# A change to a kernel

A Trainium2 kernel in raw Bass. Each change is traced through the code before it is run; then its result is given, and at the end why.

## The inputs

From the reference program:

~~~python
kernel_name = 'mk_adj_preln_d2_adj_r2_4ba3f4'
_drawn_inputs = setup_inputs
def setup_inputs(seed: int=0):
    np.random.seed(seed)
    _w = jnp.asarray
    def _rec_inputs():
        import jax
        import jax.numpy as jnp
        _gk = jax.random.key(seed)
        x = -0.0005207 + 1.001 * jax.random.normal(jax.random.fold_in(_gk, 1), (4096, 128), jnp.float32)
        _a = jax.random.bernoulli(jax.random.fold_in(_gk, 2), 0.000488281, (4096, 4096))
        adj = _a.astype(jnp.int32)
        return (x, adj)
    x, adj = _rec_inputs()
    def _L0_gnn_setup():
        import jax, jax.numpy as jnp
        import numpy as np
        N, IN_DIM, OUT_DIM = (4096, 128, 128)
        NEG_INF = -1000000000.0
        key = jax.random.key(seed)
        k1, k2, k3, k4 = jax.random.split(key, 4)
        X = jax.random.normal(k1, (N, IN_DIM), dtype=jnp.float32)
        A = jax.random.randint(k2, (N, N), 0, 2).astype(jnp.int32)
        W_fc = jax.random.normal(k3, (IN_DIM, OUT_DIM), dtype=jnp.float32) * (1.0 / np.sqrt(IN_DIM))
        b_fc = jnp.zeros((OUT_DIM,), dtype=jnp.float32)
        w_att = jax.random.normal(k4, (2 * OUT_DIM,), dtype=jnp.float32) * (1.0 / np.sqrt(2 * OUT_DIM))
        b_att = jnp.zeros((), dtype=jnp.float32)
        return {'X': X, 'A': A, 'W_fc': W_fc, 'b_fc': b_fc, 'w_att': w_att, 'b_att': b_att}
    _L0_gnn_all = _L0_gnn_setup()
    _L0_gnn_in = {k: v for k, v in _L0_gnn_all.items() if k in ('W_fc', 'b_fc', 'w_att', 'b_att')}
    del _L0_gnn_all
    def _L1_gnn_setup():
        import jax, jax.numpy as jnp
        import numpy as np
        NUM_HEADS = 4
        ALPHA = 0.2
        NEG_INF = -9000000000000000.0
        LN_EPS = 1e-05
        key = jax.random.key(seed)
        k_x, k_adj, k_W, k_a, k_g, k_b = jax.random.split(key, 6)
        N, Fin, Fout = (2048, 128, 128)
        head_dim = Fout // NUM_HEADS
        x = jax.random.normal(k_x, (N, Fin), dtype=jnp.float32)
        adj = jax.random.randint(k_adj, (N, N), 0, 2, dtype=jnp.int32)
        lim_W = 1.414 * np.sqrt(6.0 / (Fin + Fout))
        W = jax.random.uniform(k_W, (Fin, Fout), jnp.float32, -lim_W, lim_W)
        lim_a = 1.414 * np.sqrt(6.0 / (2 * head_dim + 1))
        a = jax.random.uniform(k_a, (2 * head_dim, 1), jnp.float32, -lim_a, lim_a)
        gamma = jax.random.normal(k_g, (Fout,), dtype=jnp.float32) * 0.1 + 1.0
        beta = jax.random.normal(k_b, (Fout,), dtype=jnp.float32) * 0.1
        return {'x': x, 'adj': adj, 'W': W, 'a': a, 'gamma': gamma, 'beta': beta}
    _L1_gnn_all = _L1_gnn_setup()
    _L1_gnn_in = {k: v for k, v in _L1_gnn_all.items() if k in ('W', 'a', 'gamma', 'beta')}
    del _L1_gnn_all
    return {'x': x, 'adj': adj, 'L0_gnn_W_fc': _L0_gnn_in['W_fc'], 'L0_gnn_b_fc': _L0_gnn_in['b_fc'], 'L0_gnn_w_att': _L0_gnn_in['w_att'], 'L0_gnn_b_att': _L0_gnn_in['b_att'], 'L1_gnn_W': _L1_gnn_in['W'], 'L1_gnn_a': _L1_gnn_in['a'], 'L1_gnn_gamma': _L1_gnn_in['gamma'], 'L1_gnn_beta': _L1_gnn_in['beta']}
def setup_inputs(seed=0):
    import zlib
    import numpy as np
    out = dict(_drawn_inputs(seed))
    spreads = {'L0_gnn_b_fc': (0.0, 0.1)}
    factors = {}
    for name, (base, spread) in spreads.items():
        noise = np.random.default_rng([zlib.crc32(name.encode()), seed]).standard_normal(out[name].shape)
        drawn = base * np.exp(spread * noise) if base else spread * noise
        out[name] = jnp.asarray(drawn.astype(out[name].dtype))
    for name, factor in factors.items():
        out[name] = (out[name] * factor).astype(out[name].dtype)
    return out
~~~

## The kernel

This version passes the check below. Parts that the changes do not touch are left out, as marked.

~~~python
import concourse.bass as bass
from concourse import mybir
from contextlib import ExitStack
def gnn_two_layers(nc, x, adj, w_fc, b_fc, w_att, b_att, w1, a1, gamma, beta, out):
    f32 = mybir.dt.float32
    bf16 = mybir.dt.bfloat16
    f16 = mybir.dt.float16
    f8 = mybir.dt.float8e4
    i32 = mybir.dt.int32
    u32 = mybir.dt.uint32
    u16 = mybir.dt.uint16
    i8 = mybir.dt.int8
# ... lines 13 to 16 left out
    N, D = x.shape
    P = 128
    NB = N // P
    NT = NB // 2
    HEADS = 4
    DH = D // HEADS
    C0 = D + 1
    W0 = 3 * C0 + 1
    C1 = DH + 1
# ... lines 26 to 34 left out
    BANK = 512
    x_v = x.rearrange("(t m p) d -> m t (p d)", m=P, p=2)
    out_v = out.rearrange("(t m p) d -> m t (p d)", m=P, p=2)
# ... lines 38 to 41 left out
    with ctx:
        def sb(name, shape, dt):
            return ctx.enter_context(nc.sbuf_tensor(name, shape, dt))
        def sem(name):
            return ctx.enter_context(nc.semaphore(name))
# ... lines 47 to 71 left out
        arena_b = sb("arena_b", [P, V0_BYTES + GB * DH * 4], u8)
# ... lines 73 to 77 left out
        a1_row = part(arena_b, 20224, [2 * DH], f32)
        ROW_ATT, ROW_FC, ROW_BETA, ROW_A1, ROW_B = 0, 2 * D, 3 * D, 4 * D, 4 * D + 2 * DH
        weight_rows = part(arena_a, 36864, [640], f32)[0:1, :]
        by_att = [part(arena_b, 20480 + n * 1024, [2, D], f32) for n in range(2)]
        by_a1 = part(arena_b, 22528, [2, HEADS, DH], f32)
# ... lines 83 to 88 left out
        v1 = part(arena_b, 0, [GROUPS, 3, C1], bf16)
        v1_bytes = GROUPS * W1 * 2
        res_bytes = GB * 2 * C1 * 4
        res = part(arena_b, v1_bytes, [GB, 2, C1], f32)
        xb = part(arena_b, V0_BYTES, [2, 2, D], f32)
        units = [arena_a[:, 16384 + n * 4096:16384 + (n + 1) * 4096] for n in range(6)]
        at_b = v1_bytes + res_bytes
        units += [arena_b[:, at_b + n * 4096:at_b + (n + 1) * 4096] for n in range(RING - 6)]
        unit_i8 = [v.bitcast(i8).rearrange("p (i b) -> p i b", b=2) for v in units]
        unit_u16 = [v.bitcast(u16) for v in units]
        unit_u32 = [v.bitcast(u32) for v in units]
        unit_f8 = [v.bitcast(f8).rearrange("p (i b) -> p i b", b=2) for v in units]
        arena_d = sb("arena_d", [P, 2 * E0 * 4], u8)
        wx0 = part(arena_d, 0, [E0], f32)
        bias0 = part(arena_d, E0 * 4, [E0], f32)
        ac = part(arena_d, 0, [HEADS, 2, NB], f32)
        spare = sb("spare", [P, 2 * P + E1 + D], f32)
        ident, ones = spare[:, 0:P], spare[:, P:2 * P]
        wx1, hsum0 = spare[:, 2 * P:2 * P + E1], spare[:, 2 * P + E1:2 * P + E1 + D]
        lone_rows = spare[:, 0:GB * DH].rearrange("p (n c) -> p n c", c=DH)
        ident_h = sb("ident_h", [P, P], f16)
        hsum1 = sb("hsum1", [P, HEADS, C1], f32)
        late = sb("late", [P, 2 * QB * C1], f32)
        gam, bet = late[:, 0:D], late[:, D:2 * D]
        agg = late[:, 2 * D:2 * D + 2 * C0].rearrange("p (k c) -> p k c", k=2)
        cent_hT = sb("cent_hT", [P, 2 * QB * C1], f32)
        cent = cent_hT[:, 0:2 * D].rearrange("p (k d) -> p k d", k=2)
        hT = cent_hT[:, 2 * D:4 * D].rearrange("p (k d) -> p k d", k=2)
        prods = [v.rearrange("p (j b c) -> p j b c", b=2, c=C1) for v in (late[:, :], cent_hT[:, :])]
        stats = sb("stats", [P, 2, 6], f32)
        mv = sb("mv", [P, NB, 2], f32)
        std = sb("std", [P, NB], f32)
        rstd = sb("rstd", [P, NB], f32)
        bd = sb("bd", [P, HEADS, NB, 2], f32)
        nsj = sb("nsj", [P, HEADS, NB], f32)
        lone = sb("lone", [P, NB], f32)
        fac = sb("fac", [P, NB], f32)
        wj = sb("wj", [P, NB], f32)
        small = sb("small", [P, 16], f32)
        columns = sb("columns", [P, 8], f32)
        eps, neg_half, max_neg, batt = [columns[:, k:k + 1] for k in range(4)]
# ... lines 130 to 136 stand in the diff
        si_flat = [part(arena_d, 4 * D, [HEADS * GB], f32),
                   agg[:, :, :].rearrange("p k c -> p (k c)")[:, 0:HEADS * GB]]
        siT = [part(arena_d, 0, [P], f32)[0:HEADS * GB, :], hsum0[0:HEADS * GB, :]]
        ps = ctx.enter_context(nc.psum_tensor("ps", [P, 8 * BANK], f32))
        ps_words = [ps[:, k * BANK:(k + 1) * BANK].bitcast(f16) for k in range(2)]
        ps_codes = [ps[:, k * BANK:(k + 1) * BANK].bitcast(u16) for k in range(2)]
        ps_l0 = [[ps[:, (2 + 2 * u + k) * BANK:(2 + 2 * u + k) * BANK + W0] for k in range(2)]
                 for u in range(2)]
        ps_l0_pair = [ps[:, (2 + 2 * u) * BANK:(4 + 2 * u) * BANK].rearrange("p (k c) -> p k c", k=2)
                      for u in range(2)]
        ps_t = ps[:, 6 * BANK:6 * BANK + 2 * D].rearrange("p (k c) -> p k c", k=2)
        ps_p = ps[:, 7 * BANK:7 * BANK + 2 * E1].rearrange("p (k c) -> p k c", k=2)
        ps_t2 = [ps_t, ps[:, 4 * BANK:4 * BANK + 2 * D].rearrange("p (k c) -> p k c", k=2)]
        ps_p2 = [ps_p, ps[:, 5 * BANK:5 * BANK + 2 * E1].rearrange("p (k c) -> p k c", k=2)]
        hT2 = [hT[:, :, :], cent[:, :, :]]
        ps_si = [ps[0:HEADS * GB, at:at + P] for at in (6 * BANK + 2 * D, 2 * BANK)]
        ps_rows = [ps[:, 2 * BANK:2 * BANK + 4 * D], ps[:, 3 * BANK:3 * BANK + 2 * DH + 1]]
        ps_colsum = ps[:, 6 * BANK + P:6 * BANK + P + D]
        ps_acc = ps[:, :].rearrange("p (b c) -> p b c", c=BANK)
        waits_passed = sem("waits_passed")
        X_LOADS = 4
# ... lines 158 to 199 left out
        x1_made = sem("x1_made")
# ... lines 201 to 212 left out
        bexp_in = sem("bexp_in")
# ... lines 214 to 216 left out
        exps_made = sem("exps_made")
# ... lines 218 to 227 left out
        q_used = sem("q_used")
        rest_used = sem("rest_used")
        bank_done = sem("bank_done")
        bank_read = sem("bank_read")
# ... lines 232 to 254 left out
        o_norm = sem("o_norm")
        o_gam = sem("o_gam")
        o_gam_dve = sem("o_gam_dve")
        o_made = sem("o_made")
        o_made_dve = sem("o_made_dve")
        o_out = sem("o_out")
        NU = NT
        BANKS = 8
# ... lines 263 to 270 left out
        OG = 4
        NOG = NB // OG
        FIRST_GROUPS, POOL_GROUPS, VECTOR_GROUPS, SHARED_GROUPS = (0, 1, 2), (3,), (4,), (5, 6, 7)
# ... lines 274 to 285 left out
        def mean_variance(dve, raw, done, first, count, steps):
# ... lines 287 to 290 left out
            nc.vector.tensor_tensor(total, even, odd, ALU.add).then_inc(done, 1)
            nc.vector.tensor_tensor(var, raw[:, :, 2], raw[:, :, 5], ALU.add).then_inc(done, 1)
            dve.wait_ge(done, steps + 3)
            nc.vector.tensor_scalar(mean, total, 0.5, None, ALU.mult).then_inc(done, 1)
            nc.vector.tensor_tensor(gap2, gap, gap, ALU.mult).then_inc(done, 1)
            nc.vector.tensor_scalar(var, var, 1.0 / D, None, ALU.mult).then_inc(done, 1)
            dve.wait_ge(done, steps + 6)
            nc.vector.scalar_tensor_tensor(out=var, in0=gap2, scalar=0.25, in1=var,
                                           op0=ALU.mult, op1=ALU.add).then_inc(done, 1)
# ... lines 300 to 321 left out
        def v1_quarter(q, js=slice(0, QB)):
# ... lines 323 to 325 left out
        def v1_product(eng, waiter, h, q):
            prod4, _, _ = v1_quarter(q)
            js = slice(q * QB, (q + 1) * QB)
# ... lines 329 to 331 left out
            bd_h = bd[:, h, js, :]
            eng.tensor_copy(prod4[:, :, :, DH], bd_h)
            rows = hx[:, js, h * DH:(h + 1) * DH]
            eng.tensor_tensor(prod4[:, :, :, 0:DH], rows.unsqueeze(2).to_broadcast([P, QB, 2, DH]),
                              bd_h.unsqueeze(3).to_broadcast([P, QB, 2, DH]), ALU.mult)\
# ... lines 337 to 345 left out
        def v1_high(act, h, q):
            _, prod, dst = v1_quarter(q)
            act.wait_ge(v1_prod, h * NQ + q + 1)
            if h > 0:
                act.wait_ge(rest_used, (h - 1) * (2 * NU) + NU + (q + 1) * (QB // 2) + 2)
# ... lines 351 to 355 left out
        def o_rows(n):
            return hx[:, n * OG:(n + 1) * OG, 0:D]
        def o_x1_rows(n):
            return o_x1_half[n // (NOG // 2)][:, n % (NOG // 2) * OG:(n % (NOG // 2) + 1) * OG, :]
        block = ctx.enter_context(nc.Block())
        @block.sync
        def _(sp):
            for n in range(X_LOADS):
                ts = slice(n * NT // X_LOADS, (n + 1) * NT // X_LOADS)
                sp.dma_start(xin.rearrange("p (t q) d -> p t (q d)", q=2)[:, ts], x_v[:, ts]).then_inc(x_in[n], 16)
            def masks_read(t, q):
                if q == 0:
                    sp.wait_ge(masked_act, t)
                else:
                    at = DVE_Q.index(q)
                    sp.wait_ge(masked, t * len(DVE_Q) + at + 1 - len(DVE_Q))
            def body(t):
                for q in range(4):
                    if not isinstance(t, int) or t > 0:
                        masks_read(t, q)
                    sp.dma_start(stage[q], adj_v[t, q // 2][:, (q % 2) * HALF:(q % 2 + 1) * HALF])\
                      .then_inc(adj_in[q], 16)
            sp.wait_ge(w_in, 16 * 6)
# ... lines 379 to 381 left out
            with sp.Fori(2, NT // 2) as half:
                body(half * 2)
                body(half * 2 + 1)
            si_v = si_dram.rearrange("(g h b) m -> h g (b m)", h=HEADS, g=2)
            def rows(h, g):
                sp.dma_start(srow[g], si_v[h, g].partition_broadcast(P)).then_inc(srow_in[g], 16)
            def first_rows(g):
                masks_read(NT, g)
                sp.wait_ge(siT_made, g + 1)
                n = HEADS * GB
                sp.dma_start(si_dram[g * n:(g + 1) * n], siT[g]).then_inc(si_out[g], 16)
                sp.wait_ge(si_out[g], 16)
# ... lines 394 to 396 left out
            def row_free(w):
                sp.wait_ge(cmp_act, (w + 1) * NU)
                sp.wait_ge(cmp_dve, w * DVE_CMPS + len(units_of(w)))
                sp.wait_ge(rest_used, w * NU + NU - 2 + 2)
            for w in range(2, 2 * HEADS):
                row_free(w - 2)
                rows(w // 2, w % 2)
            sp.wait_ge(v1_made, HEADS * NQ)
            sp.dma_start(gam, gamma.partition_broadcast(P)).then_inc(gb_in, 16)
            for u in range(2):
                sp.wait_ge(x1_stored[u], 16 * (NT // 2))
            for g in range(2):
                row_free(2 * HEADS - 2 + g)
                sp.dma_start(o_x1_half[g].rearrange("p (t q) d -> p t (q d)", q=2),
                             x1_dram[:, g * (GB // 2):(g + 1) * (GB // 2)]).then_inc(o_x1[g], 16)
            def store(n):
                sp.dma_start(out_v[:, n * (OG // 2):(n + 1) * (OG // 2)],
                             o_x1_rows(n).rearrange("m (t p) d -> m t (p d)", p=2)).then_inc(o_out, 16)
            for n in FIRST_GROUPS:
                sp.wait_ge(o_made_dve, n + 1)
                store(n)
# ... lines 418 to 427 stand in the diff
            nc.gpsimd.memset(ident_h[:, :], 0.0).then_inc(zeros, 1)
            nc.gpsimd.memset(ones[:, :], 1.0).then_inc(consts, 1)
            nc.gpsimd.memset(eps[:, :], EPS).then_inc(consts, 1)
            nc.gpsimd.memset(neg_half[:, :], -0.5).then_inc(consts, 1)
            pool.wait_ge(zeros, 2)
            for m in (ident, ident_h):
                nc.gpsimd.affine_select(out=m[:, :], in_=m[:, :], compare_op=ALU.not_equal, fill=1.0,
                                        base=0, pattern=[[-1, P]], channel_multiplier=1).then_inc(consts, 1)
            nc.gpsimd.memset(pair_sum[:, :, :], 0.0).then_inc(pair_steps, 1)
            def keep_rows(s):
                v = s % 2
                pool.wait_ge(cent_made, NT + s + 1)
                nc.gpsimd.tensor_tensor(xb[:, v], xb[:, v], bet[:, :].unsqueeze(1).to_broadcast([P, 2, D]), ALU.add)\
                    .then_inc(x1_beta, 1)
                pool.wait_ge(x1_beta, s + 1)
                pool.dma_start(x1_dram[:, s], flat(xb[:, v])).then_inc(x1_stored[v], 16)
                if s + 2 < NT:
                    pool.wait_ge(x1_stored[v], 16 * (s // 2 + 1))
                    pool.dma_start(flat(xb[:, v]), x_v[:, s + 2]).then_inc(xb_in[v], 16)
            pool.wait_ge(rows_made, 5)
            for s in range(2):
                pool.dma_start(flat(xb[:, s]), x_v[:, s]).then_inc(xb_in[s], 16)
            for t in range(NT):
                pool.wait_ge(h0_made, t + 1)
                pool.wait_ge(pair_steps, t + 1)
                nc.gpsimd.tensor_tensor(pair_sum[:, :, :], pair_sum[:, :, :], hx[:, 2 * t:2 * t + 2, 0:D], ALU.add)\
                    .then_inc(pair_steps, 1)
            pool.wait_ge(colsum_read, 1)
            nc.gpsimd.memset(colsum[:, :], 0.0).then_inc(colsum_steps, 1)
            pool.wait_ge(colsum_steps, 1)
# ... lines 458 to 463 stand in the diff
                    pool.wait_ge(colsum_steps, B + 2)
            def add_adjacency(h, g, n):
                u = (2 * h + g) * NU + n
                pool.wait_ge(q_used, u + 3)
                pool.dma_start(unit_u16[slot(u)], adj_word[:, n, g * HALF:(g + 1) * HALF],
                               accum_op=ALU.add).then_inc(rest_in[slot(u)], 16)
            def summing(h, g):
                pool.wait_ge(bank_read, (2 * h + g + 1) * BANKS + 1)
            def rows_for_lone(h, g):
                if h + g > 0:
                    pool.wait_ge(head_out, 2 * h + g)
                nc.gpsimd.tensor_tensor(lone_rows, lone[:, g * GB:(g + 1) * GB].unsqueeze(2).to_broadcast([P, GB, DH]),
                                        hsum1[:, h:h + 1, 0:DH].to_broadcast([P, GB, DH]), ALU.mult)\
                    .then_inc(lone_made, 1)
            for h in range(HEADS):
                for g in range(2):
                    for n in range(NU):
                        if n not in FLIPPED:
                            add_adjacency(h, g, n)
                    summing(h, g)
# ... lines 484 to 491 left out
            pool.wait_ge(bank_read, 2 * HEADS * BANKS + 1)
            for k, n in enumerate(POOL_GROUPS):
                pool.wait_ge(o_norm, n + 1)
                nc.gpsimd.tensor_tensor(o_rows(n), o_rows(n), gam[:, :].unsqueeze(1).to_broadcast([P, OG, D]),
                                        ALU.mult).then_inc(o_gam, 1)
                pool.wait_ge(o_gam, k + 1)
                nc.gpsimd.tensor_tensor(o_x1_rows(n), o_rows(n), o_x1_rows(n), ALU.add).then_inc(o_made, 1)
        @block.scalar
        def _(act):
            act.dma_start(wx0[:, 0:D], w_fc).then_inc(w_in, 16)
            for at, n, vector in ((ROW_ATT, 2 * D, w_att), (ROW_FC, D, b_fc), (ROW_BETA, D, beta),
                                  (ROW_A1, 2 * DH, a1.rearrange("n o -> (n o)")), (ROW_B, 1, b_att)):
# ... lines 504 to 521 left out
            for to, of in ((att_row, ps_rows[0][:, 0:2 * D]), (bias0[:, 0:D], ps_rows[0][:, 2 * D:3 * D]),
                           (bet, ps_rows[0][:, 3 * D:4 * D]), (a1_row, ps_rows[1][:, 0:2 * DH]),
                           (batt, ps_rows[1][:, 2 * DH:2 * DH + 1])):
# ... lines 525 to 534 left out
            for t in range(NT):
                if t < NT // 2:
                    for B in (NT + 2 * t, NT + 2 * t + 1):
                        last = nc.scalar.activation(xin[:, B, :], xin[:, B, :], ACT.Relu,
                                                    bias=neg_mean[:, B:B + 1])
# ... lines 540 to 550 left out
            def cast_high(c):
                js = slice(c * CH, (c + 1) * CH)
                act.wait_ge(v0_scaled, c + 1)
                nc.scalar.activation(v0_parts[:, js, 0, :], hx[:, js, 0:C0], ACT.Copy).then_inc(v0_high, 1)
            def cast_middle(c):
                js = slice(c * CH, (c + 1) * CH)
# ... lines 557 to 600 left out
            def deviation(g):
                blk = slice(g * GB, (g + 1) * GB)
# ... lines 603 to 608 left out
            def compare_unit(h, g, n):
                u = (2 * h + g) * NU + n
                if user_before(u) is not None:
                    act.wait_ge(rest_used, user_before(u) + 3)
# ... lines 613 to 620 left out
            for half in range(2, NT // 2 - 1):
                body(half * 2, 0, True, True)
                body(half * 2 + 1, 1, True, True)
# ... lines 624 to 633 left out
                act.wait_ge(rstd_made, s + 1)
                for k in range(2):
                    nc.scalar.activation(row(hx, 2 * s + k), ps_p[:, k, :], ACT.Copy,
                                         scale=rstd[:, 2 * (s % 2) + k:2 * (s % 2) + k + 1]).then_inc(h1_made, 1)
            deviation0(NT - 3)
            act.wait_ge(q_made, 2)
            act.wait_ge(srow_in[0], 16)
            act.wait_ge(masked, NT * len(DVE_Q))
            compare_unit(0, 0, 0)
            turned_rows(NT - 3)
            deviation0(NT - 2)
            compare_unit(0, 0, 1)
            compare_unit(0, 0, 2)
            projected_rows(NT - 3)
            turned_rows(NT - 2)
            projected_rows(NT - 2)
            compare_unit(0, 0, 3)
            deviation0(NT - 1)
            turned_rows(NT - 1)
            nc.scalar.activation(columns[:, 6:7], eps[:, :], ACT.Exp).then_inc(exp_table, 1)
            projected_rows(NT - 1)
# ... lines 655 to 661 stand in the diff
            compare_block(0, 0, 4, 1).then_inc(cmp_act, 1)
            act.wait_ge(si_out[0], 16)
            act.wait_ge(aexp_in, 2)
            for k, t_k in enumerate((t_b, t_c)):
                nc.scalar.activation(ac[:, :, k, :], t_k, ACT.Exp).then_inc(exps_made, 1)
            act.wait_ge(nsj_late, 1)
            for h in range(HEADS):
                for g in range(2):
                    if h + g > 0:
                        act.wait_ge(srow_in[g], h * 16 + 16)
                    for jj in range(PAIRS):
                        at = (2 * h + g) * PAIRS + jj
                        if at * 2 > EARLY:
                            compare_unit(h, g, 2 * jj)
                        if at in EARLY_MIDDLES:
                            v1_middle(act, *V1_MIDDLES[at])
                        if at * 2 + 1 > EARLY:
                            compare_unit(h, g, 2 * jj + 1)
                        if at in V1_MIDDLES and at not in EARLY_MIDDLES:
                            v1_middle(act, *V1_MIDDLES[at])
                        if at in V1_HIGHS:
                            v1_high(act, *V1_HIGHS[at])
            def normalise(g, groups):
# ... lines 685 to 690 stand in the diff
            deviation(0)
            normalise(0, FIRST_GROUPS + POOL_GROUPS)
            deviation(1)
            normalise(1, SHARED_GROUPS)
        @block.vector
        def _(dve):
            for b in range(NB):
                if b % (NB // X_LOADS) == 0:
                    dve.wait_ge(x_in[b // (NB // X_LOADS)], 16)
                nc.vector.bn_stats(raw0[:, b, :], xin[:, b, :]).then_inc(stats_made, 1)
            dve.wait_ge(stats_made, NB)
            mean_variance(dve, raw0, aggr_made, 0, NB, 0)
            dve.wait_ge(aggr_made, 7)
            nc.vector.tensor_scalar(neg_mean, mv[:, :, 0], -1.0, None, ALU.mult).then_inc(neg_mean_made, 1)
            def centre(t):
                for B in (2 * t, 2 * t + 1):
                    last = nc.vector.tensor_scalar(xin[:, B, :], xin[:, B, :], mv[:, B, 0:1], 0.0,
                                                   ALU.subtract, ALU.max)
                last.then_inc(cent_made, 2)
            centre(0)
            dve.wait_ge(w_in, 16 * 6)
            dve.wait_ge(rows_made, 5)
            att = att_row.rearrange("p (k d) -> p k d", k=2)
            nc.vector.tensor_tensor(by_att[0], wx0[:, 0:D].unsqueeze(1).to_broadcast([P, 2, D]), att, ALU.mult)\
# ... lines 715 to 717 left out
            nc.vector.tensor_reduce(wx0[:, D:E0], by_att[0], AX, ALU.add).then_inc(wx_made, 1)
            for t in range(2, NT // 2):
                centre(t)
            nc.vector.tensor_tensor(by_att[1], bias0[:, 0:D].unsqueeze(1).to_broadcast([P, 2, D]), att, ALU.mult)\
                .then_inc(wx_products, 1)
            dve.wait_ge(wx_products, 2)
            nc.vector.tensor_reduce(bias0[:, D:E0], by_att[1], AX, ALU.add).then_inc(bias_made, 1)
# ... lines 725 to 728 left out
            def compare(t, q):
# ... lines 730 to 732 left out
                nc.vector.tensor_scalar(mask[q], stage[q], 0.0, -0.5, ALU.is_gt, ALU.add, saturate=False).then_inc(masked, 1)
            def scaled(t, u):
                dve.wait_ge(proj_done, t + 1)
                for k in range(2):
                    last = nc.vector.scalar_tensor_tensor(
                        out=row(hx, t * 2 + k, slice(0, E0)), in0=ps_p2[u][:, k, 0:E0],
                        scalar=rstd[:, bass.ds(t * 2 + k, 1)], in1=bias0[:, :], op0=ALU.mult, op1=ALU.add)
                last.then_inc(h0_made, 1)
            first_block = {1: 1, 3: 2, 5: 3}
            def score_weights():
                dve.wait_ge(w1_in, 16)
                nc.vector.tensor_tensor(
                    by_a1, wx1[:, 0:D].rearrange("p (h d) -> p h d", d=DH).unsqueeze(1).to_broadcast([P, 2, HEADS, DH]),
                    a1_row.rearrange("p (k d) -> p k d", k=2).unsqueeze(2).to_broadcast([P, 2, HEADS, DH]),
                    ALU.mult).then_inc(wx_products, 1)
                dve.wait_ge(wx_products, 3)
                nc.vector.tensor_reduce(wx1[:, D:E1].rearrange("p (k h) -> p k h", k=2), by_a1, AX, ALU.add)\
# ... lines 750 to 758 left out
            nc.vector.tensor_scalar(fac[:, :], hx[:, :, D], batt[:, :], None, ALU.add).then_inc(fac_steps, 1)
            dve.wait_ge(max_row, 1)
            nc.vector.reduce_max(small[0:1, 2:3], ps[0:1, 5 * BANK:5 * BANK + P], AX).then_inc(max_one, 1)
            dve.wait_ge(max_all, 1)
            nc.vector.tensor_scalar(max_neg[:, :], ps[:, 7 * BANK:7 * BANK + 1], -1.0, None, ALU.mult)\
# ... lines 764 to 774 left out
            def scale_rows(c):
                js = slice(c * CH, (c + 1) * CH)
                dve.wait_ge(pair_steps, 1 + (c + 1) * (CH // 2))
                nc.vector.tensor_tensor(hx[:, js, 0:C0], hx[:, js, 0:C0],
                                        wj[:, js].unsqueeze(2).to_broadcast([P, CH, C0]), ALU.mult)\
                    .then_inc(v0_scaled, 1)
            def take_high(c):
                js = slice(c * CH, (c + 1) * CH)
# ... lines 783 to 785 left out
            def make_low(c):
                js = slice(c * CH, (c + 1) * CH)
# ... lines 788 to 807 left out
            def compare_second(h, g, jj, k):
                u = h * (2 * NU) + g * NU + jj * 2 + k
                if user_before(u) is not None:
                    dve.wait_ge(rest_used, user_before(u) + 3)
                j = jj * 4 + 2 * k + 1
                nc.vector.tensor_scalar(unit_i8[slot(u)][:, :, 1], srow[g], nsj[:, h, j:j + 1],
                                        float(ONE), ALU.is_gt, ALU.mult).then_inc(cmp_dve, 1)
# ... lines 815 to 822 left out
            def take(t, u, has0, has2, has3, half):
                s, v = t - 2, 1 - u
                two = bass.ds(t * 2 - 4, 2)
                def made(k):
                    dve.wait_ge(epi, t * EPI + (k - 2 * EPI))
                def step_sum():
                    dve.wait_ge(l0_done, t * 2 - 2)
                    nc.vector.tensor_reduce(
                        agg[:, :, :], ps_l0_pair[u][:, :, 0:3 * C0].rearrange("p k (s c) -> p k c s", s=3),
                        AX, ALU.add).then_inc(epi, 1)
                    nc.vector.tensor_scalar(lone[:, two], ps_l0_pair[u][:, :, W0 - 1], 0.0, None, ALU.is_equal)\
                        .then_inc(l0_read, 1)
                def step_weight():
                    made(1)
                    nc.vector.tensor_tensor(small[:, 0:2], agg[:, :, D], fac[:, two], ALU.mult).then_inc(epi, 1)
                def step_count():
                    made(2)
                    dve.wait_ge(l0_read, t - 1)
                    nc.vector.scalar_tensor_tensor(out=small[:, 2:4], in0=lone[:, two], scalar=float(N),
                                                   in1=small[:, 0:2], op0=ALU.mult, op1=ALU.add)\
                        .then_inc(epi, 1)
                def step_reciprocal():
                    made(3)
                    nc.vector.reciprocal(small[:, 4:6], small[:, 2:4]).then_inc(epi, 1)
                def step_factors():
                    made(4)
                    nc.vector.tensor_tensor(small[:, 6:8], fac[:, two], small[:, 4:6], ALU.mult)
                    nc.vector.tensor_tensor(small[:, 8:10], lone[:, two], small[:, 4:6], ALU.mult)\
                        .then_inc(epi, 1)
                def step_rows():
                    made(5)
                    dve.wait_ge(xb_in[u], half * 16)
                    for k in range(2):
                        last = nc.vector.scalar_tensor_tensor(
                            out=xb[:, u, k, :], in0=agg[:, k, 0:D], scalar=small[:, 6 + k:7 + k],
                            in1=xb[:, u, k, :], op0=ALU.mult, op1=ALU.add)
                    last.then_inc(epi, 1)
                def step_lone_rows():
                    made(6)
                    for k in range(2):
                        last = nc.vector.scalar_tensor_tensor(
                            out=xb[:, u, k, :], in0=hsum0[:, :], scalar=small[:, 8 + k:9 + k],
                            in1=xb[:, u, k, :], op0=ALU.mult, op1=ALU.add)
                    last.then_inc(x1_made, 1)
                def step_statistics():
                    dve.wait_ge(x1_made, t - 1)
# ... lines 869 to 920 left out
            def thresholds(blocks):
                return nc.vector.tensor_scalar(nsj[:, :, blocks], sj[:, :, blocks], -1.0, None, ALU.mult)
            for half in range(2, NT // 2):
                take(half * 2, 0, True, True, True, half)
                if half == NT // 2 - 2:
                    flatten_si(0)
                    thresholds(slice(0, GB)).then_inc(q_made, 2)
                take(half * 2 + 1, 1, True, True, True, half)
            take(NT, 0, False, True, True, NT // 2)
            dve.wait_ge(q_made, 2)
            dve.wait_ge(srow_in[0], 16)
            dve.wait_ge(masked, NT * len(DVE_Q))
            compare_second(0, 0, 0, 1)
            keep_near(0, 0, 0, 0)
            keep_near(0, 0, 0, 1)
            take(NT + 1, 1, False, True, True, NT // 2)
            take(NT + 2, 0, False, False, True, NT // 2 + 1)
            keep_near(0, 0, 1, 0)
            compare_second(0, 0, 1, 1)
            dve.wait_ge(h1_made, 2 * NT)
            nc.vector.reduce_max(max4[:, :], sj, AX).then_inc(tr_max, 1)
            flatten_si(1)
            dve.wait_ge(tr_pe, 1)
            nc.vector.reduce_max(small[0:HEADS, 0:1], ps[0:HEADS, 6 * BANK:6 * BANK + P], AX)\
                .then_inc(tr_steps, 1)
            dve.wait_ge(tr_steps, 1)
            nc.vector.tensor_scalar(diag4[:, :], ident[0:HEADS, 0:HEADS], small[0:HEADS, 0:1], None, ALU.mult)\
                .then_inc(tr_diag, 1)
            dve.wait_ge(tr_pe, 2)
            nc.vector.tensor_copy(max4[:, :], ps[:, 7 * BANK:7 * BANK + HEADS]).then_inc(tr_steps, 1)
# ... lines 951 to 961 stand in the diff
                row_max = xb[:, 0].rearrange("p k d -> p (k d)")[:, 0:HEADS * NB].rearrange("p (h j) -> p h j", j=NB)
                dve.wait_ge(x1_stored[0], 16 * (NT // 2))
                nc.vector.scalar_tensor_tensor(out=row_max, in0=t_b, scalar=SLOPE, in1=t_b, op0=ALU.mult,
                                               op1=ALU.max).then_inc(tr_steps, 1)
                dve.wait_ge(tr_steps, 4)
                nc.vector.scalar_tensor_tensor(out=t_c, in0=t_b, scalar=SLOPE, in1=row_max, op0=ALU.mult,
                                               op1=ALU.subtract).then_inc(aexp_in, 1)
                dve.wait_ge(aexp_in, 1)
                nc.vector.tensor_tensor(t_b, t_b, row_max, ALU.subtract).then_inc(aexp_in, 1)
            def flip_far(h, g, n):
                u = (2 * h + g) * NU + n
                if n not in FLIPPED:
                    return
                dve.wait_ge(q_used, u + 3)
                nc.vector.tensor_tensor(unit_u32[slot(u)], unit_u32[slot(u)], adjacency(g, n // 2, n % 2),
                                        ALU.bitwise_xor).then_inc(rest_made, 1)
            def sums(h, g):
                if h + g > 0:
                    dve.wait_ge(head_out, h * 2 + g)
                for n in range(BANKS):
                    if n < BANKS - 1:
                        dve.wait_ge(bank_done, h * (2 * BANKS - 2) + g * (BANKS - 1) + n + 1)
                    else:
                        dve.wait_ge(rest_used, h * (2 * NU) + (g + 1) * NU + 2)
                    nc.vector.tensor_reduce(
                        res[:, 2 * n:2 * n + 2].rearrange("p a b c -> p (a b) c"),
                        ps_acc[:, n, 0:4 * W1].rearrange("p (a s c) -> p a c s", s=3, c=C1), AX, ALU.add)\
                        .then_inc(bank_read, 1)
# ... lines 990 to 993 left out
            def fin_factors(h, g):
                dve.wait_ge(bank_read, (2 * h + g + 2) * BANKS)
                dve.wait_ge(exps_made, 4)
                factors = ac[:, h, :, g * GB:(g + 1) * GB].rearrange("p k n -> p n k")
                nc.vector.tensor_tensor(res, res, factors.unsqueeze(3).to_broadcast([P, GB, 2, C1]), ALU.mult)\
                    .then_inc(fin_steps, 1)
            def fin_both(h, g):
                fin_done(2 * h + g, 1)
                nc.vector.tensor_tensor(near, near, far, ALU.add).then_inc(fin_steps, 1)
            def fin_den(h, g):
                fin_done(2 * h + g, 2)
                nc.vector.scalar_tensor_tensor(out=head_den, in0=lone[:, g * GB:(g + 1) * GB], scalar=float(N),
                                               in1=near[:, :, DH], op0=ALU.mult, op1=ALU.add)\
                    .then_inc(fin_steps, 1)
            def fin_reciprocal(h, g):
                fin_done(2 * h + g, 3)
                nc.vector.reciprocal(head_rden, head_den).then_inc(fin_steps, 1)
            def fin_add_lone(h, g):
                dve.wait_ge(lone_made, 2 * h + g + 1)
                nc.vector.tensor_tensor(near[:, :, 0:DH], near[:, :, 0:DH], lone_rows, ALU.add)\
                    .then_inc(fin_steps, 1)
            def fin_rows(h, g):
                fin_done(2 * h + g, 5)
                dve.wait_ge(v1_prod, (h + 1) * NQ)
                nc.vector.tensor_tensor(hx[:, g * GB:(g + 1) * GB, h * DH:(h + 1) * DH], near[:, :, 0:DH],
                                        head_rden.unsqueeze(2).to_broadcast([P, GB, DH]), ALU.mult)\
                    .then_inc(head_out, 1)
            def half_quarter(n):
                _, prod, dst = v1_quarter(0, slice(n * 4, n * 4 + 4))
                nc.vector.tensor_copy(dst[:, :, 0, :], prod).then_inc(v1_half, 1)
                dve.wait_ge(v1_half, 4 * n + 1)
                nc.vector.tensor_tensor(prod, prod, dst[:, :, 0, :], ALU.subtract).then_inc(v1_half, 1)
                dve.wait_ge(v1_half, 4 * n + 2)
                nc.vector.tensor_copy(dst[:, :, 1, :], prod).then_inc(v1_half, 1)
                dve.wait_ge(v1_half, 4 * n + 3)
                nc.vector.tensor_tensor(dst[:, :, 2, :], prod, dst[:, :, 1, :], ALU.subtract)\
                    .then_inc(v1_half if n == 0 else v1_made, 1)
# ... lines 1031 to 1036 stand in the diff
                half_quarter(1)
            def row_statistics(g, rows):
                for n in rows:
                    last = nc.vector.bn_stats(o_raw[:, n, :], hx[:, g * GB + n, 0:D])
                return last
            def scales(g):
                blk = slice(g * GB, (g + 1) * GB)
                dve.wait_ge(o_std, g + 1)
                nc.vector.reciprocal(rstd[:, blk], std[:, blk]).then_inc(o_rstd, 1)
                dve.wait_ge(o_rstd, g + 1)
                nc.vector.scalar_tensor_tensor(out=o_bias[:, blk], in0=mv[:, blk, 0], scalar=-1.0,
                                               in1=rstd[:, blk], op0=ALU.mult, op1=ALU.mult)\
                    .then_inc(o_bias_made, 1)
            def pair(h, g, jj):
                w = 2 * h + g
                at = w * PAIRS + jj
                before = ((h, 0) if g else (h - 1, 1)) if h + g > 0 else None
                if jj == 0:
                    dve.wait_ge(srow_in[g], h * 16 + 16)
                if at == 3:
                    for n in range(2):
# ... lines 1058 to 1148 left out
            def scaled_rows(n):
                nc.vector.tensor_tensor(o_rows(n), o_rows(n), gam[:, :].unsqueeze(1).to_broadcast([P, OG, D]),
                                        ALU.mult).then_inc(o_gam_dve, 1)
            def finished_rows(n, k):
                dve.wait_ge(o_gam_dve, k)
                nc.vector.tensor_tensor(o_x1_rows(n), o_rows(n), o_x1_rows(n), ALU.add).then_inc(o_made_dve, 1)
            def first_group(k):
                n = FIRST_GROUPS[k]
                dve.wait_ge(o_norm, n + 1)
                scaled_rows(n)
                finished_rows(n, k + 1)
# ... lines 1160 to 1171 left out
            fin_add_lone(H, 1)
            fin_rows(H, 1)
            dve.wait_ge(head_out, 2 * HEADS)
            row_statistics(1, range(GB)).then_inc(o_stats, 1)
            dve.wait_ge(o_stats, 2)
            mean_variance(dve, o_raw, o_aggr, GB, GB, 7)
            scales(1)
            dve.wait_ge(o_x1[1], 16)
            made = len(FIRST_GROUPS)
            for n in VECTOR_GROUPS:
                for B in range(n * OG, (n + 1) * OG):
                    last = nc.vector.scalar_tensor_tensor(out=hx[:, B, 0:D], in0=hx[:, B, 0:D],
                                                          scalar=mv[:, B, 0:1], in1=gam[:, :],
                                                          op0=ALU.subtract, op1=ALU.mult)
                made += 1
                last.then_inc(o_gam_dve, 1)
                dve.wait_ge(o_gam_dve, made)
                for B in range(n * OG, (n + 1) * OG):
                    to = o_x1_rows(n)[:, B - n * OG, :]
                    last = nc.vector.scalar_tensor_tensor(out=to, in0=hx[:, B, 0:D],
                                                          scalar=rstd[:, B:B + 1], in1=to,
# ... lines 1193 to 1202 stand in the diff
            def flip(t, u, rows_of, read):
                if t < NT // 2:
                    pe.wait_ge(cent_made, 2 * (t + 1))
                elif t < NT:
                    pe.wait_ge(cent_act, t + 1 - NT // 2)
                else:
                    pe.wait_ge(cent_made, t + 1)
                if read > 0:
                    pe.wait_ge(hT_made, read)
                for k in range(2):
                    last = nc.tensor.transpose(ps_t2[u][:, k, :], rows_of(k), ident[:, :])
                last.then_inc(cent_T, 1)
            def project(t, u, w, cols):
                pe.wait_ge(hT_made, t + 1)
                for k in range(2):
                    last = nc.tensor.matmul(ps_p2[u][:, k, 0:cols], hT2[u][:, k, :], w[:, 0:cols],
                                            start=True, stop=True)
                last.then_inc(proj_done, 1)
            def turn(B, halves=(0, 1)):
                for hf in halves:
                    n = 2 * B + hf
                    t, q = B // 2, 2 * (B % 2) + hf
# ... lines 1225 to 1235 left out
            for to, at, n in ((ps_rows[0], 0, 4 * D), (ps_rows[1], ROW_A1, 2 * DH + 1)):
# ... lines 1237 to 1251 left out
            nc.tensor.matmul(ps[0:1, 5 * BANK:5 * BANK + P], small[:, 0:1], ident[:, :],
                             start=True, stop=True).then_inc(max_row, 1)
            pe.wait_ge(max_one, 1)
            nc.tensor.matmul(ps[:, 7 * BANK:7 * BANK + 1], ones[0:1, :], small[0:1, 2:3],
                             start=True, stop=True).then_inc(max_all, 1)
            def aggregate(B, chunks=range(NCH)):
                s = B // 2
                pe.wait_ge(adj_kept, 2 * B + 2)
                if B % 2 == 0 and s >= 2:
                    pe.wait_ge(l0_read, s - 1)
                for c in chunks:
                    if s < 2:
                        pe.wait_ge(v0_made, c + 1)
                    for J in range(c * CH, (c + 1) * CH):
                        last = nc.tensor.matmul(ps_l0[s % 2][B % 2], adj_f8[:, J // 2, B * P:(B + 1) * P, J % 2],
# ... lines 1267 to 1281 left out
            for c in range(NCH):
# ... lines 1283 to 1286 left out
                for B in range(2 if c < 4 else 3 if c < 5 else 4):
                    aggregate(B, [c])
# ... lines 1289 to 1294 left out
                if c == 3:
                    pe.wait_ge(pair_steps, NT + 1)
                    for k in range(2):
                        last = nc.tensor.matmul(ps_colsum, ones[:, :], pair_sum[:, k, :], start=(k == 0), stop=(k == 1))
# ... lines 1299 to 1320 left out
            nc.tensor.matmul(ps[0:HEADS, 6 * BANK:6 * BANK + P], max4[:, :], ident[:, :],
# ... lines 1322 to 1324 left out
            nc.tensor.matmul(ps[:, 7 * BANK:7 * BANK + HEADS], ones[0:HEADS, :], diag4[:, :],
                             start=True, stop=True).then_inc(tr_pe, 1)
            pe.wait_ge(colsum_steps, NB + 1)
            for k, grants in enumerate((q_used, rest_used)):
                at = 5 * BANK + k * (D // 2)
                nc.tensor.matmul(ps[:, at:at + D // 2], ones[:, :], colsum[:, k * (D // 2):(k + 1) * (D // 2)],
# ... lines 1331 to 1341 left out
            def near_first(h, g):
                pe.wait_ge(q_made, (2 * h + g) * NU + 4)
                for n in range(GB):
                    if n % 2 == 0:
                        pe.wait_ge(bank_read, (2 * h + g) * BANKS + n // 2 + 1)
# ... lines 1347 to 1361 left out
            def far_unit(h, g, jj, k):
# ... lines 1363 to 1366 left out
                last.then_inc(rest_used, 1)
            def far_last(h, g):
                for k in range(2):
                    far_ready((2 * h + g) * NU + NU - 2 + k)
                for n in range(GB):
# ... lines 1372 to 1374 left out
                    if n == GB - 1:
                        last.then_inc(rest_used, 2)
# ... lines 1377 to 1402 left out
def kernel(**inputs):
# ... lines 1404 to 1415 left out
    for i, (shape, dtype) in enumerate(_OUTS):
# ... lines 1417 to 1422 left out
~~~

## The check

Each version is built for the chip and then run in the instruction-level simulator with its race detector on. The run must end, and the outputs must be finite and agree with the reference within bounds. A version can fail by a data race, a semaphore race, a deadlock, NaN or inf, wrong values, a read of memory that it has not written, or a refusal by the build. The simulator fills memory that was never written with NaN and refuses most reads of bytes that still belong to an earlier tile.

## Change 1, to the kernel above

~~~diff
--- before.py
+++ after.py
@@ -130,7 +130,7 @@
         max4 = sb("max4", [P, HEADS], f32)
         diag4 = sb("diag4", [HEADS, HEADS], f32)
         pair_sum = bd[:, :, :, :].rearrange("p h j k -> p (h j k)").rearrange("p (k d) -> p k d", d=D)
-        colsum = bd[:, :, :, :].rearrange("p h j k -> p (h j k)")[:, 0:D]
+        colsum = pair_sum[:, 0, :]
         t_a = cent[:, 0, :].rearrange("p (h b) -> p h b", b=NB)
         t_b = cent[:, 1, :].rearrange("p (h b) -> p h b", b=NB)
         t_c = hT[:, 0, :].rearrange("p (h b) -> p h b", b=NB)
@@ -418,10 +418,15 @@
             for k, n in enumerate(POOL_GROUPS):
                 sp.wait_ge(o_made, k + 1)
                 store(n)
-            for k, n in enumerate(VECTOR_GROUPS + SHARED_GROUPS):
-                sp.wait_ge(o_made_dve, len(FIRST_GROUPS) + k + 1)
-                store(n)
-            sp.wait_ge(o_out, 16 * NOG)
+            sp.wait_ge(o_made_dve, len(FIRST_GROUPS) + 1)
+            store(VECTOR_GROUPS[0])
+            for k, n in enumerate(SHARED_GROUPS):
+                for half in range(2):
+                    sp.wait_ge(o_made_dve, len(FIRST_GROUPS) + 2 * k + half + 2)
+                    rows_2 = o_x1_rows(n)[:, half * (OG // 2):(half + 1) * (OG // 2), :]
+                    sp.dma_start(out_v[:, n * (OG // 2) + half], rows_2.rearrange("m p d -> m (p d)"))\
+                      .then_inc(o_out, 16)
+            sp.wait_ge(o_out, 16 * (NOG + len(SHARED_GROUPS)))
         @block.gpsimd
         def _(pool):
             nc.gpsimd.memset(ident[:, :], 0.0).then_inc(zeros, 1)
@@ -458,6 +463,8 @@
             for s in range(NT):
                 keep_rows(s)
                 pool.wait_ge(h1_made, 2 * s + 2)
+                if s == NT - 2:
+                    pool.wait_ge(x1_made, NT)
                 for B in (2 * s, 2 * s + 1):
                     nc.gpsimd.tensor_tensor(colsum[:, :], colsum[:, :], row(hx, B, slice(0, D)), ALU.add)\
                         .then_inc(colsum_steps, 1)
@@ -655,7 +662,6 @@
             act.wait_ge(transposed, 4 * NT)
             compare_block(0, 0, 4, 0)
             act.wait_ge(bexp_in, 1)
-            act.wait_ge(rest_used, 2)
             for k, slope in enumerate((1.0, SLOPE)):
                 nc.scalar.activation(bd[:, :, :, k], t_a, ACT.Exp, scale=slope).then_inc(exps_made, 1)
             copy_si(1)
@@ -685,6 +691,8 @@
                 act.wait_ge(o_bias_made, g + 1)
                 for n in groups:
                     for B in range(n * OG, (n + 1) * OG):
+                        if n in SHARED_GROUPS and B == n * OG + OG // 2:
+                            last.then_inc(o_norm, 1)
                         last = nc.scalar.activation(hx[:, B, 0:D], hx[:, B, 0:D], ACT.Identity,
                                                     scale=rstd[:, B:B + 1], bias=o_bias[:, B:B + 1])
                     last.then_inc(o_norm, 1)
@@ -951,11 +959,12 @@
             dve.wait_ge(tr_steps, 2)
             wide = max4[:, :].unsqueeze(2).to_broadcast([P, HEADS, NB])
             nc.vector.tensor_tensor(t_a, sj, wide, ALU.subtract).then_inc(bexp_in, 1)
-            dve.wait_ge(rest_used, 2)
-            nc.vector.tensor_copy(hsum1[:, :, 0:DH], ps[:, 5 * BANK:5 * BANK + D]
-                                  .rearrange("p (h d) -> p h d", d=DH)).then_inc(bank_read, BANKS)
             thresholds(slice(GB, NB)).then_inc(nsj_late, 1)
             dve.wait_ge(nsj_late, 1)
+            def row_sums():
+                dve.wait_ge(rest_used, 2)
+                nc.vector.tensor_copy(hsum1[:, :, 0:DH], ps[:, 5 * BANK:5 * BANK + D]
+                                      .rearrange("p (h d) -> p h d", d=DH)).then_inc(bank_read, BANKS)
             def row_exponents():
                 nc.vector.tensor_tensor(t_b, si, wide, ALU.add).then_inc(tr_steps, 1)
                 dve.wait_ge(tr_steps, 3)
@@ -1031,6 +1040,7 @@
             def first_quarter():
                 dve.wait_ge(x1_beta, NT)
                 v1_product(nc.vector, dve, 0, 0)
+                row_sums()
                 dve.wait_ge(v1_prod, 1)
                 half_quarter(0)
             def second_half():
@@ -1193,10 +1203,16 @@
                                                           op0=ALU.mult, op1=ALU.add)
                 last.then_inc(o_made_dve, 1)
             for k, n in enumerate(SHARED_GROUPS):
-                dve.wait_ge(o_norm, NOG // 2 + k + 1)
-                made += 1
-                scaled_rows(n)
-                finished_rows(n, made)
+                for half in range(2):
+                    two = slice(half * (OG // 2), (half + 1) * (OG // 2))
+                    dve.wait_ge(o_norm, NOG // 2 + 2 * k + half + 1)
+                    made += 1
+                    nc.vector.tensor_tensor(o_rows(n)[:, two], o_rows(n)[:, two],
+                                            gam[:, :].unsqueeze(1).to_broadcast([P, OG // 2, D]), ALU.mult)\
+                        .then_inc(o_gam_dve, 1)
+                    dve.wait_ge(o_gam_dve, made)
+                    nc.vector.tensor_tensor(o_x1_rows(n)[:, two], o_rows(n)[:, two], o_x1_rows(n)[:, two], ALU.add)\
+                        .then_inc(o_made_dve, 1)
         @block.tensor
         def _(pe):
             pe.wait_ge(consts, 5)
~~~

### Trace

1. The diff, hunk by hunk.
 - `colsum` is respelled as `pair_sum[:, 0, :]`, which lies in `bd`.
 - SP: the shared groups' stores become two half stores each, and the final `o_out` count changes.
 - Pool: `pool.wait_ge(x1_made, NT)` is added at `s == NT - 2`.
 - ACT: `act.wait_ge(rest_used, 2)` is removed before the two Exp writes into `bd`.
 - ACT `normalise`: one extra `o_norm` increment per shared group.
 - DVE: the copy of bank 5 into `hsum1`, with its wait on `rest_used` and its `bank_read` increment, moves into `row_sums()`.
 - DVE `first_quarter` calls `row_sums()` after `v1_product`.
 - DVE tail: the shared groups are processed in halves.

2. Constants. N = 4096, D = 128, NB = 32, NT = 16, HEADS = 4, OG = 4, NOG = 8. `bd` is [128, 4, 32, 2], or 256 f32 per partition. `pair_sum` views the same 256 as [2, 128], and `pair_sum[:, 0, :]` is floats 0 to 127. The old `colsum` was `[:, 0:D]` of the same flat view, also floats 0 to 127. Hunk 1 moves nothing: `colsum` still lies inside `bd`, over heads 0 and 1 of `bd[:, h, j, k]`.

3. Tail counts, `o_norm`. Groups 0 to 3 add 4. Each shared group adds one increment on row block `n * OG + 1` (when B reaches `n * OG + 2`, `last` is the previous activation of the same group) and one on its last block: 4 + 6 = 10. DVE waits for `NOG // 2 + 2 * k + half + 1`, which is 5, 6, 7, 8, 9, 10. The Trainium skill's PSUM page states that the ScalarE queue is strict FIFO, so each second activation's increment stands behind the first of its pair. The wait matches.

4. Tail counts, `o_made_dve` and `o_gam_dve`. First groups give 3, the vector group makes 4, shared halves make 5 to 10. `made` runs 5 to 10 for the `o_gam_dve` waits. SP waits `3 + 1 = 4`, then `3 + 2*k + half + 2` = 5 to 10. Stores: 3 first, 1 pool, 1 vector, 6 halves = 11, and the last wait is 16 * (8 + 3) = 176. These agree.

5. Tail shapes. `out_v[:, n * 2 + half]` is [128, 256]. `rows_2` is [128, 2, 128] flattened to [128, 256] over contiguous rows. For n = 5, half 1: out pair 11, blocks 22 and 23; local rows 2 and 3 of the group. The `[P, OG // 2, D]` broadcast of `gam` matches `o_rows(n)[:, two]`. All operands are SBUF on DVE. This closes.

6. Does the new Pool wait for `x1_made` 16 hang? `step_lone_rows` increments once per `take`, t = 2 to 17, so 16 comes with `take(NT + 1, ...)`. That step needs `xb_in[u]` at `half * 16` = 128, the eighth load of slot 1. Loads on slot 1 are s = 1 at the start and s + 2 = 3, 5, ..., 15 from `keep_rows`; the last, into pair 15, is issued in `keep_rows(13)`, before Pool reaches s = 14. The visible DVE instructions ahead of it need nothing from Pool past s = 13. No cycle shows in the printed lines.

7. Does `row_sums` after `v1_product` hang? It waits for `rest_used` 2, from the second colsum matmul on PE, which waits for `colsum_steps` 33 from Pool. Pool's adds need `h1_made` 32, from ACT's `projected_rows(NT - 1)`. Nothing printed on that path waits for the `bank_read` that `row_sums` raises. `near_first(0, 0)` waits for `bank_read` 1 to 8, and the single increment of 8 serves them. For bank 5 it needs 6, met only after the copy has read bank 5. `summing(0, 0)` waits for 9, so `hsum1` is written before `rows_for_lone` reads it. This closes as far as printed.

8. Now the removed ACT wait. ACT writes:
 `act.wait_ge(bexp_in, 1)`
 `nc.scalar.activation(bd[:, :, :, k], t_a, ACT.Exp, scale=slope)`
 For k = 0 the even floats 0, 2, ..., 254 are written; for k = 1 the odd ones. Together they cover `colsum`, floats 0 to 127.

9. Who else touches floats 0 to 127 then? Pool: `nc.gpsimd.tensor_tensor(colsum[:, :], colsum[:, :], row(hx, B, slice(0, D)), ALU.add)`, for B = 0 to 31, the last two after `h1_made` 32. PE: `pe.wait_ge(colsum_steps, NB + 1)` followed by matmuls whose moving operand is `colsum[:, k * (D // 2):(k + 1) * (D // 2)]`, floats 0 to 63 granting `q_used` and 64 to 127 granting `rest_used`. The old wait for `rest_used` 2 put the Exp writes behind both matmuls, and through `colsum_steps` 33 behind all of Pool's adds.

10. Does `bexp_in` 1 replace it? It is raised by DVE's `nc.vector.tensor_tensor(t_a, sj, wide, ...)`. That instruction stands behind `tr_steps` 2, raised by the copy of `max4` after `tr_pe` 2. On PE, the matmul that completes `tr_pe` 2 is issued before `pe.wait_ge(colsum_steps, NB + 1)`. So `bexp_in` proves that PE has finished the maximum's matmul, and says nothing about the colsum matmuls behind it, nor about Pool's last adds. DVE's own wait for `rest_used` 2 stood after the `bexp_in` instruction and has moved later still.

11. Does another ACT wait order it? `transposed` at 64 counts the adjacency turns. Block 31's aggregate waits `adj_kept` 64, which depends on those turns, and the last rows of `h1` come after that; the count can be full before the colsum matmuls. `h1_made` is raised by ACT itself, and both chains start from it: Pool's last adds on one side, the maximum on DVE and PE on the other. The body of `compare_block` is left out. `compare_unit` would wait on `rest_used` only for a slot with an earlier user, and then for at least 3, a count that the later far-side work raises; unit 4 in the first lap of the ring gives no visible reason for such a wait.

12. Does the new `x1_made` wait help? It is on Pool, and delays the adds for s = 14 and 15. It makes Pool later relative to ACT, and gives ACT no ordering at all.

13. A trip by hand. `h1_made` reaches 32. Pool runs `keep_rows(15)`, waits for `h1_made` 32, then does two chained adds to reach `colsum_steps` 33. Meanwhile DVE reduces, PE transposes, DVE scales, PE multiplies, DVE copies and raises `bexp_in`. ACT may then write `bd` while Pool still accumulates into it or PE reads it. The Trainium skill's architecture page says engines run in parallel and synchronise only through semaphores, so unsynchronised access to the same memory is a hazard. Here write against write (ACT, Pool) and write against read (ACT, PE) are both unordered.

14. Weighing. The tail halves, the deferred copy and the Pool wait close on the printed lines. The respelled `colsum` remains in `bd`, and the only printed wait that kept the Exp writes behind its readers is gone. The detector is expected to report unordered accesses to `bd` on any timing; wrong column sums or exponents would only be the later consequence. The forecast is a data race on `bd`, ACT's Exp against Pool's adds or PE's colsum matmuls.

Verdict before the run: it fails with a data race (chance of passing: 5 in 100).

### Result

The version failed with a data race.

~~~text
RaceCondition: Single-core race (core 0)
WRITE(bd) without proper synchronization with prior op READ(bd) which is PE instruction #1675, but this WRITE is only synchronized with PE instructions through #1674.
Prior Instruction I-5531 :  PE Matmult out=[dt.float32@ps_set+2560:[[4096, 128], [1, 64]]] in=[dt.float32@bd_set:[[256, 128], [1, 64]], dt.float32@spare_set+128:[[520, 128], [1, 128]]] start_tensor_calc=True stop_tensor_calc=True tile_size=(128, 128) tile_position=(0, 0)  update:S[q_used]+=2
Current Instruction I-1162 : ACT Activation wait:S[bexp_in]>=1 out=[dt.float32@bd_set:[[256, 128], [2, 128]]] in=[dt.float32@cent_hT_set:[[528, 128], [1, 128]], 0, 1, 0] func=ActivationFunctionType.Exp  update:S[exps_made]++1
~~~

## Trying a fix

Steps 8 to 10 found it: ACT's Exp, I-1162, waits only for `bexp_in`, which covers PE through #1674, while #1675, I-5531, reads `bd` floats 0 to 63 as `colsum` and grants `q_used`. The removed `rest_used` wait is the fault; restoring it also covers Pool and the second matmul.

~~~diff
--- before.py
+++ after.py
@@ -663,4 +663,5 @@
             compare_block(0, 0, 4, 0)
             act.wait_ge(bexp_in, 1)
+            act.wait_ge(rest_used, 2)
             for k, slope in enumerate((1.0, SLOPE)):
                 nc.scalar.activation(bd[:, :, :, k], t_a, ACT.Exp, scale=slope).then_inc(exps_made, 1)
~~~

`rest_used` 2 comes from the second column-sum matmul, behind `q_used` on PE and behind all 32 adds through `colsum_steps` 33, so both Exp writes follow every use of `colsum`. Neither chain needs `exps_made`, so no printed cycle arises. DVE's deferred `row_sums` and the split tail stay. The remaining risk is a left-out DVE wait ahead of `first_quarter` that needs `bank_read` first, which the race would have hidden; it looks small. Chance of passing: 87 in 100.

The patched version passed the check.

The run confirms that the restored wait removes the race and that no deadlock follows in the simulator; the patched version was not run on a chip. The patch cures the fault. It gives up one part of the change, the earlier start of ACT's Exp writes, while the deferred `row_sums` and the split tail stay. Moving `colsum` to storage outside `bd` would be another place to mend. The Pool wait for `x1_made` was not tested alone.

## Why change 1 failed

The rule comes from the Trainium skill's architecture page: engines run in parallel and synchronise only through semaphores, so a write must be ordered, directly or through a chain of semaphores, behind every earlier use of the bytes on another engine, under whatever name. In the kernel before, ACT's own wait, on the count that the last column-sum matmul grants, protected `bd`. A chip has the same hazard, and an early Exp would corrupt the column sums; not run.

The trace in hindsight. The forecast was right. Step 10 decided it.

The result settles step 11's doubt about other ACT waits as far as PE goes: whatever the left-out body of `compare_block` holds, no wait ordered the first Exp behind the first column-sum matmul. The second pair, ACT's Exp against Pool's adds, is likely unordered too in the failing version, but the message does not name it.

Steps 6 and 7 rested on printed lines. The patched version keeps both the Pool wait and `row_sums()` after `v1_product`, and its run ended, so neither hangs in the simulator.

To carry over. When a change removes a wait before a write into a buffer, list every earlier reader and writer of its bytes under every name, and check that the remaining waits, directly or through other semaphores, cover each of them. A semaphore that is raised by an earlier instruction on the reader's engine does not cover the reader. If the buffer is moved instead, recheck the next writer of its new home.
